# A change to a kernel

A Trainium2 kernel in raw Bass. Each change is traced through the code before it is run; then its result is given, and at the end why.

## The inputs

From the reference program:

~~~python
kernel_name = 'mk_cond_resid_d4_seqx_r4_a2c222'
~~~

The reference program's inputs, by name, type and shape:

~~~text
x: float32 [8, 512, 256]
cond_1024: float32 [8, 256]
L0_cond_W1: float32 [256, 256]
L0_cond_b1: float32 [256]
L0_cond_W2: float32 [256, 256]
L0_cond_b2: float32 [256]
L1_cond_router_W: float32 [512, 8]
L1_cond_router_bias: float32 [8]
L1_cond_w1: float32 [256, 512]
L1_cond_w3: float32 [256, 512]
L1_cond_w2: float32 [512, 256]
L1_cond_W1e: float32 [8, 256, 256]
L1_cond_W2e: float32 [8, 256, 256]
L2_cond_Wx: float32 [256, 1024]
L2_cond_Wh: float32 [256, 1024]
L2_cond_b: float32 [1024]
L3_cond_W: float32 [256, 512]
L3_cond_b: float32 [256]
L3_cond_alpha: float32 [256]
~~~

## The kernel

This version passes the check below. Parts that the changes do not touch are left out, as marked.

~~~python
from contextlib import ExitStack
import numpy as np
import concourse.bass as bass
from concourse import mybir
F32, F16, BF16, U32 = mybir.dt.float32, mybir.dt.float16, mybir.dt.bfloat16, mybir.dt.uint32
ALU = mybir.AluOpType
ACT = mybir.ActivationFunctionType
AX = mybir.AxisListType
B, T, D = 8, 512, 256
P = 128
KD = D // P
STEPS = 16
TOK = STEPS * B
CHUNKS = T // STEPS
PART = STEPS // 2
PTOK = PART * B
PARTS = T // PART
HS, HE, E = 512, 256, 8
HB = KD * B
SCALE = 256.0
SHARED = 2
UNITS = SHARED + E
SUMS = UNITS - 1
ROUTE = 15
LAG = PART + 2
IG_TILES, FO_TILES = (0, 1, 6, 7), (2, 3, 4, 5)
TILES = [("ig", j) for j in range(4)] + [("fo", j) for j in range(4)]
FIRST_UP = STEPS + PART - 1
def base(c):
    return STEPS * c - FIRST_UP
PIECES = {
    -14: [("router",)],
    -1: [("up", 0, 0, 0, 3)],
    0: [("up", 0, 0, 3, 6), ("up", 0, 1), ("up", 0, 2), ("up", 0, 3)],
    2: [("up", 1, 0), ("up", 1, 1), ("up", 1, 2, 0, 3)],
    3: [("up", 1, 2, 3, 6), ("up", 1, 3), ("up", 2, 0), ("up", 2, 1)],
    4: [("down", 0, 0)],
    5: [("down", 0, 1), ("up", 3, 0)],
    6: [("up", 3, 1), ("down", 1, 0), ("down", 1, 1)],
    7: [("down", 2, 0), ("down", 2, 1), ("up", 4, 0)],
    8: [("up", 4, 1), ("down", 3, 0), ("down", 3, 1)],
    9: [("up", 5, 0), ("up", 5, 1)],
    10: [("down", 4, 0), ("down", 4, 1), ("up", 6, 0)],
    11: [("up", 6, 1), ("down", 5, 0), ("down", 5, 1)],
    12: [("up", 7, 0), ("up", 7, 1), ("down", 6, 0)],
    13: [("down", 6, 1), ("up", 8, 0), ("up", 8, 1)],
    14: [("down", 7, 0), ("down", 7, 1), ("up", 9, 0, 0, 5)],
    15: [("up", 9, 0, 5, 6), ("up", 9, 1), ("down", 8, 0), ("down", 8, 1)],
    17: [("down", 9, 0), ("down", 9, 1)],
    18: [("turn",)],
    20: [("gate", 0, 0), ("gate", 0, 1), ("gate", 0, 2), ("gate", 0, 3), ("gate", 0, 4, 0, 2)],
    21: [("gate", 0, 4, 2, 7), ("gate", 0, 5), ("gate", 0, 6)],
    22: [("gate", 0, 7)],
}
for j in range(8):
    PIECES[23 + j] = [("gate", 1, j)] if j < 2 else [("gate", 1, j, 0, 5)] if j == 2 else \
        [("gate", 1, j - 1, 5, 7), ("gate", 1, j, 0, 5 if j < 7 else 7)]
ORDER = {"gate": 0, "up": 1, "down": 2, "first gate": 3, "turn": 4, "router": 5}
UP_END = {0: 0, 1: 3, 2: 4, 3: 6, 4: 8, 5: 9, 6: 11, 7: 12, 8: 13, 9: 15}
GLU_LATE_AT = (1, 4)
HID_HI_LATE_AT = (2, 5)
HID_EARLY_AT, HID_LATE_AT = {1: 5}, {0: 3}
SUM_EARLY_AT = {2: 8, 3: 9, 4: 11, 5: 12, 6: 14, 8: 16, 9: 18}
SUM_LATE_AT = {1: 7, 7: 15}
HID_LO_EARLY_AT = {0: 4, 1: 6}
HID_LO_LATE_AT = {2: 6, 3: 8, 4: 9, 5: 10, 6: 12, 7: 13, 8: 14, 9: 16}
X1_AT, X1_SPLIT_AT, LOGITS_AT, POW_AT, ROUTING_AT = -19, -15, -13, -10, -9
X2_AT, X2_LOW_AT = 19, (19, 20)
Z_AFTER, SCAN_INPUTS_AFTER, Y_AFTER = PART, LAG, LAG + PART + 3
WARM_FROM = base(CHUNKS - 1) + 15
SPARE = {15: 2, 17: 0, 19: 18, 16: 18, 20: 3, 21: 8}
BEGIN, END = base(0) + X1_AT, T - PART + Y_AFTER + 1
FIRST = BEGIN - 1
GLU_SPLIT_AT, GLU_DOWN_SPLIT_AT = (FIRST, base(0) - 12), (2, 4)
UP_SPLIT_AT = (-10, 2, 3, 4, 6, 7, 9, 10)
DOWN_SPLIT_AT = (5, 6, 8, 9, 10, 12, 13, 15)
def live(s):
    return [(c, s - base(c)) for c in range(CHUNKS) if X1_AT <= s - base(c) <= 30]
def part_at(s, after):
    p, more = divmod(s - after, PART)
    return p if more == 0 and 0 <= p < PARTS else None
def wait(eng, sem, count):
    if count > 0:
        eng.wait_ge(sem, count)
def build(nc, x, cond, vec_cols, L0_W1, L0_W2, router_W, router_b, w1, w3, w2, W1e, W2e,
          Wx, Wh, bias_rows, L3_W, out):
    with ExitStack() as ctx:
        def sb(name, shape, dt=F32):
            return ctx.enter_context(nc.sbuf_tensor(name, shape, dt))
        def pb(name, shape):
            return ctx.enter_context(nc.psum_tensor(name, shape, F32))
        def sem(name):
            return ctx.enter_context(nc.semaphore(name))
        def pair(name, shape):
            return sb(name + "_hi", shape, F16), sb(name + "_lo", shape, F16)
        ident = sb("ident", [P, P])
        expert_row = sb("expert_row", [P, E])
        euler = sb("euler", [P, E])
        NB = 5 * KD
        pick = sb("pick", [P, NB], BF16)
        pick_tok = sb("pick_tok", [P, NB, PTOK], BF16)
        gateW1 = sb("gateW1", [P, KD, D])
        gateW2 = sb("gateW2", [P, KD, D])
        vecs = sb("vecs", [P, 3, KD])
        routerW = sb("routerW", [P, 2 * KD, E])
        router_bias = sb("router_bias", [P, E])
# ... lines 107 to 116 left out
        Wx_p, Wh_p = pair("Wx", [P, KD, 4 * D]), pair("Wh", [P, KD, 4 * D])
        router_p = pair("router", [P, KD, E])
        leak_p = pair("leakW", [P, 2 * KD, D])
        keep = sb("keep", [P, KD])
# ... lines 121 to 129 left out
        cond2 = sb("cond2", [P, KD, B])
        cond_tok = sb("cond_tok", [P, KD, STEPS, B])
        pre = sb("pre", [P, 2, KD, B])
        sig = sb("sig", [P, 2, KD, B])
# ... lines 134 to 162 left out
        norm = sb("norm", [P, 1])
        even = sb("even", [P, 1])
        evened = sb("evened", [P, E])
        combine = sb("combine", [P, 2, E])
        gate_sums = sb("gate_sums", [P, 2, 4 * HB])
        cell_gates = sb("cell_gates", [P, 2, 5 * HB])
        parts = sb("parts", [P, 2, HB])
        tanh_c = sb("tanh_c", [P, HB])
        h_both = sb("h_both", [P, 2, KD, 2, B], F16)
        h2 = sb("h2", [P, 2, KD, PART, B])
        s_add = sb("s_add", [P, 2, PART, B, KD, 2])
        s_turn = sb("s_turn", [P, B, KD, 2])
        s_links = sb("s_links", [P, B, KD, 2])
        z_of = [s_add[:, r, :, :, :, 0].rearrange("p t b k -> p k (t b)") for r in range(2)]
        s_pre = s_links[:, :, :, 1].rearrange("p b k -> p k b")
        leaked = sb("leaked", [P, KD, B])
        s_both = sb("s_both", [P, 2, KD, 2, B], F16)
        s_sums = sb("s_sums", [P, KD * B])
        s_hist = sb("s_hist", [P, 2, KD, PART, B])
        y = sb("y", [P, 2, KD, PART, B])
        ig_ps = [pb(f"ig_ps{r}", [P, 2, 4, PTOK]) for r in range(2)]
        fo_ps = [pb(f"fo_ps{r}", [P, 2, 4, PTOK]) for r in range(2)]
        up_ps = [pb(f"up_ps{r}", [P, 4, TOK]) for r in range(2)]
        tok_ps = pb("tok_ps", [P, 512])
        scan_ps = pb("scan_ps", [P, 2, KD, PTOK])
        w_cond, w_gate, w_vecs, w_bias = sem("w_cond"), sem("w_gate"), sem("w_vecs"), sem("w_bias")
        w_router = sem("w_router")
        w_glu, w_glu_down = sem("w_glu"), sem("w_glu_down")
        w_up, w_down = [sem(f"w_up{n}") for n in range(4)], [sem(f"w_down{n}") for n in range(4)]
        w_x, w_h, w_leak = sem("w_x"), sem("w_h"), sem("w_leak")
        w_high, w_low = sem("w_high"), sem("w_low")
        x_here = [sem("x_here0"), sem("x_here1")]
        y_stored = [sem("y_stored0"), sem("y_stored1")]
        consts = sem("consts")
        chain = sem("chain")
        gate_ps_ready, gate_pre, gate_tanh_ready = sem("gate_ps_ready"), sem("gate_pre"), sem("gate_tanh_ready")
        gate_hid, cond_tok_ready, cond_ps_ready = sem("gate_hid"), sem("cond_tok_ready"), sem("cond_ps_ready")
        two_ready = sem("two_ready")
        pick_ready, pick_tok_ready = sem("pick_ready"), sem("pick_tok_ready")
        bias_chain = sem("bias_chain")
        x1_ready, x1_high, x1_low = sem("x1_ready"), sem("x1_high"), sem("x1_low")
        x2_ready, x2_high, x2_low = sem("x2_ready"), sem("x2_high"), sem("x2_low")
        router_done, logits_ready, exp_ready = sem("router_done"), sem("logits_ready"), sem("exp_ready")
        route = sem("route")
        up_done = sem("up_done")
        tanh_ready, glu_half, glu_done = sem("tanh_ready"), sem("glu_half"), sem("glu_done")
        gelu_done, hid_ready = sem("gelu_done"), sem("hid_ready")
        down_done, sum_done, sum_turned = sem("down_done"), sem("sum_done"), sem("sum_turned")
        inputs_done = sem("inputs_done")
        f_done, ig_done, o_done = sem("f_done"), sem("ig_done"), sem("o_done")
        f_summed, ig_summed, o_summed = sem("f_summed"), sem("ig_summed"), sem("o_summed")
        igf_act = sem("igf_act")
        parts_done, cell_done, tanh_done = sem("parts_done"), sem("cell_done"), sem("tanh_done")
        hi_ready, h2_ready, lo_ready = sem("hi_ready"), sem("h2_ready"), sem("lo_ready")
# ... lines 217 to 222 left out
        G = 3 * D
        every = slice(None)
        SPLITS = [("router", router_p, every, every, routerW[:, 0:KD], SCALE, (w_router, 16), FIRST)]
        for q in range(SHARED):
            cols, tiles = slice(2 * P * q, 2 * P * (q + 1)), slice(2 * q, 2 * (q + 1))
            SPLITS += [(f"w1_{q}", w1_p, every, cols, w1_sb, SCALE, (w_glu, 32), GLU_SPLIT_AT[q]),
                       (f"w3_{q}", w3_p, every, cols, w3_sb, SCALE, (w_glu, 32), GLU_SPLIT_AT[q]),
                       (f"w2_{q}", w2_p, tiles, every, w2_sb, SCALE, (w_glu_down, 16), base(0) + GLU_DOWN_SPLIT_AT[q])]
        for e in range(E):
            tiles = slice(KD * e, KD * (e + 1))
            SPLITS += [(f"W1e_{e}", W1e_p, tiles, every, W1e_sb, SCALE, (w_up[e // 2], 16), base(0) + UP_SPLIT_AT[e]),
                       (f"W2e_{e}", W2e_p, tiles, every, W2e_sb, SCALE, (w_down[e // 2], 16),
                        base(0) + DOWN_SPLIT_AT[e])]
        for gate in range(4):
            cols, double = slice(D * gate, D * (gate + 1)), 2 if D * gate == G else 1
            SPLITS += [(f"Wx_{gate}", Wx_p, every, cols, Wx_sb, double * SCALE, (w_x, 16), base(0) + 16 + gate),
                       (f"Wh_{gate}", Wh_p, every, cols, Wh_sb, double * SCALE / 2, (w_h, 16), base(0) + 20 + gate // 2)]
        for n in range(2):
            tiles = slice(KD * n, KD * (n + 1))
            SPLITS += [(("Ws", "Wz")[n], leak_p, tiles, every, leakW, SCALE, (w_leak, 16), 3 + 2 * n)]
        SPLITS.sort(key=lambda split: split[-1])
        def split_count(name):
            return [split[0] for split in SPLITS].index(name) + 1
        def splits_at(s):
            for n, (_, (hi, lo), mid, cols, src, factor, arrival, when) in enumerate(SPLITS):
                if when == s:
                    yield n + 1, src[:, mid, cols], hi[:, mid, cols], lo[:, mid, cols], factor, arrival
        def hid_free(eng, c, q):
            wait(eng, down_done, UNITS * c + q - 2)
        block = ctx.enter_context(nc.Block())
        @block.sync
        def _(sp):
            def load(dst, src, s):
                sp.dma_start(dst, src).then_inc(s, 16)
            def load_x(c):
                wait(sp, x1_ready, c - 1)
                sp.dma_start(x_in[:, c % 2], x[:, :, TOK * c:TOK * (c + 1)]).then_inc(x_here[c % 2], 16)
# ... lines 260 to 273 left out
            for s in range(BEGIN, END + 1):
                for c, v in live(s):
                    if v == X1_AT + 1 and c + 2 < CHUNKS:
                        load_x(c + 2)
                p = part_at(s, Y_AFTER + 1)
                if p is not None:
                    sp.wait_ge(y_ready, KD * (p + 1))
                    sp.dma_start(out[:, :, PTOK * p:PTOK * (p + 1)], y[:, p % 2].rearrange("p k t b -> p k (t b)"))\
# ... lines 282 to 285 left out
        def _(pool):
            pool.memset(ident[:, :], 0.0).then_inc(consts, 1)
            pool.wait_ge(consts, 1)
            pool.affine_select(out=ident[:, :], in_=ident[:, :], compare_op=ALU.not_equal, fill=1.0,
                               base=0, pattern=[[-1, P]], channel_multiplier=1).then_inc(consts, 1)
            pool.iota(expert_row[:, :], pattern=[[1, E]], base=0, channel_multiplier=0,
                      allow_small_or_imprecise_dtypes=True).then_inc(consts, 1)
            pool.memset(euler[:, :], float(np.e)).then_inc(consts, 1)
            pool.memset(bias_parts[:, :], 0.0).then_inc(consts, 1)
            pool.memset(cell_gates[:, 0, 3 * HB:4 * HB], 0.0).then_inc(consts, 1)
            pool.memset(s_turn[:, :, :, :], 0.0).then_inc(consts, 1)
            pool.wait_ge(chain, CH_STATE)
# ... lines 298 to 305 left out
                def link(ins):
                    links[0] += 1
                    ins.then_inc(bias_chain, 1)
                    pool.wait_ge(bias_chain, links[0])
# ... lines 310 to 322 left out
            def behind_h(s):
                if 0 <= s < T - 1:
                    pool.wait_ge(lo_ready, s + 2)
            def behind_s_lo(scan):
                if 0 <= scan < T - 1:
                    pool.wait_ge(s_lo_ready, scan + 2)
            def add_leaked(scan):
                add = s_add[:, scan // PART % 2, scan % PART].rearrange("p b k n -> p k b n")
                pool.wait_ge(z_ready, scan // PART + 1)
                pool.wait_ge(leaked_ready, scan + 1)
                pool.tensor_tensor(add[:, :, :, 1], add[:, :, :, 0], leaked[:, :, :], ALU.add).then_inc(add_ready, 1)
            for s in range(BEGIN, END + 1):
# ... lines 335 to 354 left out
                p = part_at(s, Z_AFTER)
                if p is not None:
                    pool.wait_ge(z_high, p + 1)
                    behind_h(s)
                    pool.tensor_tensor(z_p[1][:, :, :], z_of[p % 2], z_p[0][:, :, :], ALU.subtract).then_inc(z_split, 1)
                for k in range(KD):
                    p = part_at(s, Y_AFTER + k)
                    if p is not None:
                        wait(pool, y_stored[p % 2], 16 * (p // 2))
                        pool.wait_ge(s_hist_ready, PART * (p + 1))
                        behind_h(s)
                        pool.tensor_tensor(y[:, p % 2, k].rearrange("p t b -> p (t b)"), z_of[p % 2][:, k],
                                           s_hist[:, p % 2, k].rearrange("p t b -> p (t b)"), ALU.add)\
                            .then_inc(y_ready, 1)
                for c, v in live(s):
                    if v == POW_AT:
                        pool.wait_ge(logits_ready, c + 1)
# ... lines 372 to 381 left out
        def _(act):
            def load(dst, src, s):
                act.dma_start(dst, src).then_inc(s, 16)
# ... lines 385 to 389 left out
            def split_high(s):
                for _, src, hi, _, factor, arrival in splits_at(s):
                    act.wait_ge(*arrival)
                    act.activation(hi, src, ACT.Copy, scale=factor).then_inc(w_high, 1)
            act.wait_ge(consts, CONSTS)
            act.activation(table_in[:, :], cell_gates[:, 0, 3 * HB:3 * HB + 1], ACT.Gelu)
            for n in range(2):
                act.wait_ge(gate_pre, KD * (n + 1))
                act.activation(sig[:, n], pre[:, n], ACT.Tanh, scale=0.5).then_inc(gate_tanh_ready, 1)
                if n == 0:
                    split_high(FIRST)
            def gelu(s, to):
                for c, v in live(s):
                    for q in range(SHARED, UNITS):
                        if v == UP_END[q] + 1:
                            r, sums = (UNITS * c + q) % 3, up_ps[q % 2][:, 0:2, :].rearrange("p a n -> p (a n)")
                            act.wait_ge(up_done, UNITS * c + q + 1)
                            hid_free(act, c, q)
                            if to == 0:
                                act.activation(hid_p[0][:, r], sums, ACT.Gelu, scale=1.0 / SCALE)
                            else:
                                act.activation(hid[:, r], sums, ACT.Gelu, scale=1.0 / SCALE).then_inc(gelu_done, 1)
            def next_state(scan):
                if not 0 <= scan < T:
                    return
                act.wait_ge(s_pre_done, scan + 1)
                if scan < T - 1:
                    act.activation(s_both[:, (scan + 1) % 2, :, 0, :], s_pre, ACT.Tanh, scale=0.5).then_inc(s_hi_ready, 1)
                act.activation(s_hist[:, scan // PART % 2, :, scan % PART, :], s_pre, ACT.Tanh, scale=0.5)\
                   .then_inc(s_hist_ready, 1)
            for s in range(BEGIN, END + 1):
                scan = s - LAG
                gelu(s, 0)
                next_state(scan - 1)
                split_high(s)
                gelu(s, 1)
                for c, v in live(s):
                    if v == X1_SPLIT_AT:
                        act.wait_ge(x1_ready, c + 1)
                        act.activation(x1_p[0][:, c % 2], x1T[:, c % 3], ACT.Copy).then_inc(x1_high, 1)
                    for q in range(SHARED):
                        if v == UP_END[q] + 1:
                            act.wait_ge(up_done, UNITS * c + q + 1)
                            act.activation(gate_tanh[:, q, :], up_ps[q][:, 0:2, :].rearrange("p a n -> p (a n)"),
                                           ACT.Tanh, scale=0.5 / SCALE).then_inc(tanh_ready, 1)
                    if v == X2_AT:
                        wait(act, inputs_done, c)
                        for half in range(2):
                            toks = slice(PTOK * half, PTOK * (half + 1))
                            act.wait_ge(x2_ready, 2 * c + half + 1)
                            act.activation(x2_p[0][:, :, toks], x2T[:, c % 2, :, toks], ACT.Copy).then_inc(x2_high, 1)
                if 0 <= s < T:
                    now, then = cell_gates[:, s % 2], cell_gates[:, (s + 1) % 2]
                    act.wait_ge(ig_summed, s + 1)
                    act.activation(now[:, 0:3 * HB], gate_sums[:, s % 2, 0:3 * HB], ACT.Tanh, scale=0.5 / SCALE)\
                       .then_inc(igf_act, 1)
                p = part_at(s, Z_AFTER)
                if p is not None:
                    wait(act, scan_in_done, p)
                    act.wait_ge(z_ready, p + 1)
                    act.activation(z_p[0][:, :, :], z_of[p % 2], ACT.Copy).then_inc(z_high, 1)
                if 0 <= s < T:
                    act.wait_ge(o_summed, s + 1)
                    act.activation(now[:, 4 * HB:5 * HB], gate_sums[:, s % 2, 3 * HB:4 * HB], ACT.Tanh,
                                   scale=0.5 / SCALE)
                    act.wait_ge(cell_done, s + 1)
                    act.activation(tanh_c[:, :], then[:, 3 * HB:4 * HB], ACT.Tanh, scale=0.5).then_inc(tanh_done, 1)
                if 0 <= scan < T:
                    act.wait_ge(s_summed, scan + 1)
                    act.activation(s_turn[:, :, :, 1].rearrange("p b k -> p k b"),
                                   s_sums[:, :].rearrange("p (k b) -> p k b", b=B), ACT.Tanh, scale=0.5 / SCALE).then_inc(s_sig, 1)
        @block.vector
        def _(dve):
            links = [0]
            def link(ins):
                links[0] += 1
                ins.then_inc(chain, 1)
                dve.wait_ge(chain, links[0])
            def split_low(s):
                for count, src, hi, lo, factor, arrival in splits_at(s):
                    dve.wait_ge(*arrival)
                    dve.wait_ge(w_high, count)
                    dve.scalar_tensor_tensor(out=lo, in0=src, scalar=factor, in1=hi, op0=ALU.mult,
                                             op1=ALU.subtract).then_inc(w_low, 1)
# ... lines 474 to 477 left out
            for k in range(KD):
                dve.tensor_copy(cond_tok[:, k], condT[:, k].unsqueeze(1).broadcast_to([P, STEPS, B]))\
                   .then_inc(cond_tok_ready, 1)
            dve.wait_ge(w_vecs, 16 * 2)
# ... lines 482 to 490 left out
            for n in range(2):
                dve.wait_ge(gate_ps_ready, n + 1)
                for o in range(KD):
                    dve.tensor_scalar(pre[:, n, o], tok_ps[:, HB * n + B * o:HB * n + B * (o + 1)],
                                      (1.0, 0.5)[n], vecs[:, n, o:o + 1], ALU.mult, ALU.add).then_inc(gate_pre, 1)
                dve.wait_ge(gate_tanh_ready, n + 1)
                if n == 0:
# ... lines 498 to 502 left out
                    split_low(FIRST)
                else:
                    dve.tensor_scalar(two_plus_gate[:, :, :], sig[:, 1], 0.5, 2.5, ALU.mult, ALU.add)\
                       .then_inc(two_ready, 1)
            def routing(c, u):
                def after(n):
                    dve.wait_ge(route, ROUTE * c + n)
                if u == 0:
                    dve.wait_ge(exp_ready, c + 1)
                    dve.tensor_scalar(exp_plus[:, :], exp_neg[:, :], 1.0, None, ALU.add).then_inc(route, 1)
                if u == 1:
                    after(1)
                    dve.reciprocal(scores[:, :], exp_plus[:, :]).then_inc(route, 1)
                if u == 2:
                    after(2)
                    dve.tensor_tensor(biased[:, :], scores[:, :], router_bias[:, :], ALU.add).then_inc(route, 1)
                if u == 3:
                    after(3)
                    dve.tensor_copy(took_wait[:, :], biased[:, 0:1])
                    dve.max(out=best[:, :], in_=biased[:, :]).then_inc(route, 1)
                if u == 4:
                    after(4)
                    dve.tensor_copy(took_wait[:, :], best[:, 0:1])
                    dve.max_index(best_at[:, :], best[:, :], biased[:, :]).then_inc(route, 1)
                if u == 5:
                    after(5)
                    dve.tensor_copy(best_atf[:, :], best_at[:, 0:2]).then_inc(route, 1)
                if u == 6:
                    after(6)
                    dve.tensor_scalar(is_first[:, :], expert_row[:, :], best_atf[:, 0:1], None,
                                      ALU.is_equal).then_inc(route, 1)
                if u == 7:
                    after(7)
                    dve.scalar_tensor_tensor(out=chosen[:, :], in0=expert_row[:, :], scalar=best_atf[:, 1:2],
                                             in1=is_first[:, :], op0=ALU.is_equal, op1=ALU.add).then_inc(route, 1)
                if u == 8:
                    after(8)
                    dve.scalar_tensor_tensor(out=chosen_scores[:, :], in0=scores[:, :], scalar=1.0,
                                             in1=chosen[:, :], op0=ALU.mult, op1=ALU.mult,
                                             accum_out=denom[:, :]).then_inc(route, 1)
                if u == 9:
                    after(9)
                    dve.tensor_scalar(denom_eps[:, :], denom[:, :], 1e-9, None, ALU.add).then_inc(route, 1)
                if u == 10:
                    dve.tensor_scalar(even[:, :], denom[:, :], 1e-9, 0.5, ALU.is_le, ALU.mult).then_inc(route, 1)
                if u == 11:
                    after(10)
                    dve.reciprocal(recip[:, :], denom_eps[:, :]).then_inc(route, 1)
                if u == 12:
                    after(11)
                    dve.tensor_scalar(evened[:, :], chosen[:, :], even[:, 0:1], None, ALU.mult).then_inc(route, 1)
                if u == 13:
                    after(12)
                    dve.scalar_tensor_tensor(out=norm[:, :], in0=denom[:, :], scalar=1e-9, in1=recip[:, :],
                                             op0=ALU.is_gt, op1=ALU.mult).then_inc(route, 1)
                if u == 14:
                    after(14)
                    dve.scalar_tensor_tensor(out=combine[:, c % 2, :], in0=chosen_scores[:, :],
                                             scalar=norm[:, 0:1], in1=evened[:, :], op0=ALU.mult, op1=ALU.add)\
                       .then_inc(route, 1)
# ... lines 563 to 575 left out
            def glu(c, q):
                dve.wait_ge(tanh_ready, SHARED * c + q + 1)
                dve.scalar_tensor_tensor(out=glu_tmp[:, q, :], in0=gate_tanh[:, q, :], scalar=1.0,
                                         in1=up_ps[q][:, 0:2, :].rearrange("p a n -> p (a n)"),
                                         op0=ALU.add, op1=ALU.mult).then_inc(glu_half, 1)
            def glu_hid(c, q, to):
                dve.wait_ge(glu_half, SHARED * c + q + 1)
                hid_free(dve, c, q)
                return dve.scalar_tensor_tensor(out=to[:, (UNITS * c + q) % 3], in0=glu_tmp[:, q, :],
                                                scalar=0.5 / SCALE ** 2,
                                                in1=up_ps[q][:, 2:4, :].rearrange("p a n -> p (a n)"),
                                                op0=ALU.mult, op1=ALU.mult)
            def hid_low(c, q):
                r = (UNITS * c + q) % 3
                if q < SHARED:
                    dve.wait_ge(glu_done, 2 * (SHARED * c + q + 1))
                else:
                    dve.wait_ge(gelu_done, E * c + q - SHARED + 1)
                dve.tensor_tensor(hid_p[1][:, r], hid[:, r], hid_p[0][:, r], ALU.subtract).then_inc(hid_ready, 1)
            def early(s):
                split_low(s)
                p = part_at(s, Z_AFTER)
                if p is not None:
                    c, half = p // 2, p % 2
                    dve.wait_ge(h2_ready, PART * (p + 1))
                    dve.wait_ge(x2_ready, 2 * c + half + 1)
                    wait(dve, y_ready, KD * (p - 1))
                    dve.scalar_tensor_tensor(
                        out=z_of[p % 2], in0=h2[:, p % 2].rearrange("p k t b -> p k (t b)"), scalar=0.5,
                        in1=x2T[:, c % 2, :, PTOK * half:PTOK * (half + 1)], op0=ALU.mult, op1=ALU.add)\
                        .then_inc(z_ready, 1)
                for c, v in live(s):
                    if v == X2_AT:
                        dve.wait_ge(sum_turned, c + 1)
                        dve.wait_ge(router_done, min(c + 3, CHUNKS))
                        sums = tok_ps[:, D:2 * D].rearrange("p (k n) -> p k n", k=KD)
                        for half in range(2):
                            toks = slice(PTOK * half, PTOK * (half + 1))
                            dve.scalar_tensor_tensor(out=x2T[:, c % 2, :, toks], in0=sums[:, :, toks],
                                                     scalar=1.0 / (3.0 * SCALE), in1=x1T[:, c % 3, :, toks],
                                                     op0=ALU.mult, op1=ALU.add).then_inc(x2_ready, 1)
                    for q in SUM_EARLY_AT:
                        if v == SUM_EARLY_AT[q]:
                            sum_unit(c, q)
                    if v == X1_AT:
# ... lines 621 to 623 left out
                        dve.tensor_tensor(x1T[:, c % 3].rearrange("p k (t b) -> p k t b", b=B),
                                          x_in[:, c % 2].rearrange("p k (t b) -> p k t b", b=B),
                                          two_plus_gate[:, :, :].unsqueeze(2).broadcast_to([P, KD, STEPS, B]),
                                          ALU.mult).then_inc(x1_ready, 1)
                    if v == X1_SPLIT_AT and c == 0:
                        dve.wait_ge(x1_high, 1)
                        dve.tensor_tensor(x1_p[1][:, 0], x1T[:, 0], x1_p[0][:, 0], ALU.subtract).then_inc(x1_low, KD)
# ... lines 631 to 636 left out
            def late(s):
                for c, v in live(s):
                    for q in SUM_LATE_AT:
                        if v == SUM_LATE_AT[q]:
                            sum_unit(c, q)
                    for q in range(SHARED):
                        if v == HID_HI_LATE_AT[q] and (c, q) != (0, 0):
                            glu_hid(c, q, hid_p[0]).then_inc(glu_done, 1)
                        if v == GLU_LATE_AT[q]:
                            glu(c, q)
                    if c == 0 and v == GLU_LATE_AT[0]:
                        glu_hid(0, 0, hid_p[0]).then_inc(glu_done, 1)
                        glu_hid(0, 0, hid).then_inc(glu_done, 1)
                    for q in HID_LATE_AT:
                        if v == HID_LATE_AT[q] and (c, q) != (0, 0):
                            glu_hid(c, q, hid).then_inc(glu_done, 1)
                    for q in HID_LO_LATE_AT:
                        if v == HID_LO_LATE_AT[q]:
                            hid_low(c, q)
            def route_step(s):
                for c, v in live(s):
                    if v == LOGITS_AT:
                        dve.wait_ge(router_done, c + 1)
                        dve.scalar_tensor_tensor(out=neg_logits[:, :], in0=tok_ps[:, 0:E], scalar=-1.0 / SCALE,
                                                 in1=cond_logits[:, :], op0=ALU.mult, op1=ALU.subtract)\
                           .then_inc(logits_ready, 1)
                    if ROUTING_AT <= v < ROUTING_AT + ROUTE:
                        routing(c, v - ROUTING_AT)
            def summed(to, ps, tiles, s):
                at = s % PART * B
                return dve.tensor_reduce(gate_sums[:, s % 2, to].rearrange("p (j b) -> p j b", b=B),
                                         ps[:, :, tiles, at:at + B].rearrange("p a j b -> p j b a"), AX.X, ALU.add)
            for s in range(BEGIN, END + 1):
                scan = s - LAG
                early(s)
                if 0 <= s < T:
                    half = s // PART % 2
                    now, then = cell_gates[:, s % 2], cell_gates[:, (s + 1) % 2]
                    dve.wait_ge(f_done, s + 1)
                    summed(slice(2 * HB, 3 * HB), fo_ps[half], slice(0, 2), s).then_inc(f_summed, 1)
                if 0 <= scan - 1 < T - 1:
                    dve.wait_ge(s_hist_ready, scan)
                    dve.tensor_tensor(s_both[:, scan % 2, :, 1, :],
                                      s_hist[:, (scan - 1) // PART % 2, :, (scan - 1) % PART, :],
                                      s_both[:, scan % 2, :, 0, :], ALU.subtract).then_inc(s_lo_ready, 1)
                if 0 <= s < T:
                    dve.wait_ge(ig_done, s + 1)
                    summed(slice(0, 2 * HB), ig_ps[half], slice(0, 4), s).then_inc(ig_summed, 1)
                late(s)
                if 0 <= s < T:
                    pairs = now[:, 0:4 * HB].rearrange("p (a x) -> p a x", a=2)
                    dve.wait_ge(igf_act, s + 1)
                    dve.scalar_tensor_tensor(out=parts[:, :, :], in0=pairs[:, :, 0:HB], scalar=1.0,
                                             in1=pairs[:, :, HB:2 * HB], op0=ALU.add, op1=ALU.mult)\
                       .then_inc(parts_done, 1)
                    dve.wait_ge(o_done, s + 1)
                    summed(slice(3 * HB, 4 * HB), fo_ps[half], slice(2, 4), s).then_inc(o_summed, 1)
                    dve.wait_ge(parts_done, s + 1)
                    dve.scalar_tensor_tensor(out=then[:, 3 * HB:4 * HB], in0=parts[:, 1], scalar=0.5,
                                             in1=parts[:, 0], op0=ALU.mult, op1=ALU.add).then_inc(cell_done, 1)
                if 0 <= scan < T:
                    s_at = scan % PART * B
                    dve.wait_ge(s_done, scan + 1)
# ... lines 700 to 703 left out
                if 0 <= s < T:
                    o = now[:, 4 * HB:5 * HB].rearrange("p (k b) -> p k b", b=B)
                    tc = tanh_c[:, :].rearrange("p (k b) -> p k b", b=B)
                    h_now = h2[:, s // PART % 2, :, s % PART, :]
# ... lines 708 to 725 left out
        def _(pe):
# ... lines 727 to 734 left out
            for n, w, src in ((0, gateW1, condT), (1, gateW2, hid_gate)):
                if n == 1:
                    pe.wait_ge(gate_hid, 1)
                for o in range(KD):
                    for k in range(KD):
                        at = HB * n + B * o
                        ins = mm(tok_ps[:, at:at + B], w[:, k, P * o:P * (o + 1)], src[:, k, :],
                                 start=(k == 0), stop=(k == KD - 1))
                ins.then_inc(gate_ps_ready, 1)
            def add(to, w, a, start=False):
                return mm(to, w, a, start=start, stop=True, skip_group_check=True)
            def add_split(to, W, a, start=False):
                add(to, W[0], a[0], start=start)
                add(to, W[1], a[0])
                return add(to, W[0], a[1])
            def gate_tile(c, half, n, first=0, end=7):
                which, j = TILES[n]
                ps, tile = (ig_ps, IG_TILES[j]) if which == "ig" else (fo_ps, FO_TILES[j])
                toks, cols = slice(PTOK * half, PTOK * (half + 1)), slice(P * tile, P * (tile + 1))
                to = ps[half][:, 0, j, :]
                if n == 0:
                    if c == 0 and half == 0:
                        pe.wait_ge(bias_chain, BIAS_STEPS)
                        pe.wait_ge(pick_tok_ready, 1)
                        pe.wait_ge(w_low, split_count("Wx_3"))
                    pe.wait_ge(x2_low, 2 * c + half + 1)
                if first == 0:
                    add(to, bias_parts[:, :], pick_tok[:, tile], start=(j == 0))
                products = [(k, w_part, a_part) for k in range(KD) for w_part, a_part in ((0, 0), (1, 0), (0, 1))]
                for k, w_part, a_part in products[max(first - 1, 0):end - 1]:
                    ins = add(to, Wx_p[w_part][:, k, cols], x2_p[a_part][:, k, toks])
                if half == 1 and n == len(TILES) - 1 and end == 7:
                    ins.then_inc(inputs_done, 1)
            def scan_inputs(p, o):
                if o == 0:
                    if p == 0:
                        pe.wait_ge(w_low, len(SPLITS))
                    pe.wait_ge(z_split, p + 1)
                    wait(pe, s_summed, PART * p)
                add(scan_ps[:, 0, o, :], bias_parts[:, :], pick_tok[:, 4 * KD + o], start=(o == 0))
                for k in range(KD):
                    ins = add_split(scan_ps[:, 0, o, :], [w[:, KD + k, P * o:P * (o + 1)] for w in leak_p],
                                    [a[:, k] for a in z_p])
                if o == KD - 1:
                    ins.then_inc(scan_in_done, 1)
            def up(c, q, part, first=0, end=6):
                ps = up_ps[q % 2]
                if part == 0 and first == 0:
                    if q == 0:
                        pe.wait_ge(x1_low, KD * (c + 1))
# ... lines 785 to 787 left out
                    elif q < 2 * SHARED:
                        pe.wait_ge(glu_done, 2 * (SHARED * c + q - 1))
                    else:
                        pe.wait_ge(gelu_done, E * c + q - 3)
                if c == 0 and part % 2 == 0 and first == 0:
                    pe.wait_ge(w_low, split_count(f"w{1 if part == 0 else 3}_{q}" if q < SHARED
                                                  else f"W1e_{q - SHARED}"))
                products = [(k, w_part, a_part) for k in range(KD) for w_part, a_part in ((0, 0), (1, 0), (0, 1))]
                for n, (k, w_part, a_part) in list(enumerate(products))[first:end]:
                    if q < SHARED:
                        at = 2 * P * q + P * (part % 2)
                        W = (w1_p, w3_p)[part // 2][w_part][:, k, at:at + P]
                    else:
                        W = W1e_p[w_part][:, KD * (q - SHARED) + k, P * part:P * (part + 1)]
                    ins = add(ps[:, part, :], W, x1_p[a_part][:, c % 2, k], start=(part == 0 and n == 0))
                if part == (3 if q < SHARED else 1) and end == 6:
                    ins.then_inc(up_done, 1)
            def down(c, q, part):
                if part == 0:
                    pe.wait_ge(hid_ready, UNITS * c + q + 1)
                    if q == 0:
                        wait(pe, x2_ready, 2 * c)
                        pe.wait_ge(logits_ready, min(c + 2, CHUNKS))
                    elif q >= SHARED:
                        pe.wait_ge(sum_done, SUMS * c + q - 1)
                    if c == 0:
                        pe.wait_ge(w_low, split_count(f"w2_{q}" if q < SHARED else f"W2e_{q - SHARED}"))
                W = [w[:, 2 * q + part, :] for w in w2_p] if q < SHARED else \
                    [w[:, 2 * (q - SHARED) + part, :] for w in W2e_p]
                ins = add_split(tok_ps[:, 0:D], [h[:, (UNITS * c + q) % 3, TOK * part:TOK * (part + 1)] for h in hid_p],
                                W, start=(part == 0 and q != 1))
                if part == 1:
                    ins.then_inc(down_done, 1)
            def turn(c):
                pe.wait_ge(sum_done, SUMS * (c + 1))
                for h in range(KD):
                    ins = pe.transpose(tok_ps[:, D + P * h:D + P * (h + 1)], moe_sum[:, P * h:P * (h + 1)], ident[:, :])
                ins.then_inc(sum_turned, 1)
            def router(c):
                pe.wait_ge(x1_low, KD * (c + 1))
                if c == 0:
                    pe.wait_ge(w_low, split_count("router"))
                    pe.wait_ge(two_ready, 1)
                for h in range(KD):
                    for x_part, w_part in ((0, 0), (0, 1), (1, 0)):
                        ins = add(tok_ps[:, 0:E], x1_p[x_part][:, c % 2, h], router_p[w_part][:, h],
                                  start=(h == 0 and x_part == w_part))
                ins.then_inc(router_done, 1)
            def fill_pieces(s):
                pieces = [(ORDER["first gate" if v in (20, 25) else piece[0]], c, piece)
                          for c, v in live(s) for piece in PIECES.get(v, [])]
                return sorted(pieces, key=lambda one: one[0])
            def spare_matmuls(s):
                pe.wait_ge(gelu_done, E * CHUNKS - 1)
                v = s - base(CHUNKS - 1)
                count = SPARE.get(v, 8 if part_at(s, SCAN_INPUTS_AFTER) is not None else 15 if v <= 30 else 18)
                if s >= T:
                    count = 12
                for n in range(count):
                    add(up_ps[0][:, n % 4, :], W1e_p[0][:, n % KD, P * (n % 2):P * (n % 2 + 1)],
                        x1_p[0][:, (CHUNKS - 1) % 2, n % KD], start=True)
            def fill(pieces):
                for _, c, piece in pieces:
                    if piece[0] == "gate":
                        gate_tile(c, *piece[1:])
                    elif piece[0] == "up":
                        up(c, *piece[1:])
                    elif piece[0] == "down":
                        down(c, *piece[1:])
                    elif piece[0] == "turn":
                        turn(c)
                    else:
                        router(c)
            for s in range(BEGIN, END + 1):
                scan = s - LAG
                if 0 <= s < T:
                    if s == 0:
                        pe.wait_ge(w_low, split_count("Wh_3"))
                    half, at, h = s // PART % 2, s % PART * B, h_both[:, s % 2]
                    def low_weights(ps, j, tile):
                        for k in range(KD):
                            add(ps[half][:, 0, j, at:at + B], Wh_p[1][:, k, P * tile:P * (tile + 1)], h[:, k, 0, :])
                    def high_weights(ps, j, tile):
                        for k in range(KD):
                            ins = add(ps[half][:, :, j, at:at + B], Wh_p[0][:, k, P * tile:P * (tile + 1)], h[:, k])
                        return ins
                    pe.wait_ge(hi_ready, s + 1)
                    for j in range(2):
                        low_weights(fo_ps, j, FO_TILES[j])
                    for j in range(4):
                        low_weights(ig_ps, j, IG_TILES[j])
                    pe.wait_ge(lo_ready, s + 1)
                    for j in range(2):
                        ins = high_weights(fo_ps, j, FO_TILES[j])
                    ins.then_inc(f_done, 1)
                    for j in range(4):
                        ins = high_weights(ig_ps, j, IG_TILES[j])
                    ins.then_inc(ig_done, 1)
                p = part_at(s, SCAN_INPUTS_AFTER)
                def scan_low():
                    pe.wait_ge(s_hi_ready, scan + 1)
                    for o in range(KD):
                        for k in range(KD):
                            add(scan_ps[:, 0, o, s_at:s_at + B], leak_p[1][:, k, P * o:P * (o + 1)],
                                s_both[:, scan % 2, k, 0, :])
                s_at = scan % PART * B
                pieces = fill_pieces(s)
                if p is not None:
                    scan_inputs(p, 0)
                elif 0 <= scan < T:
                    scan_low()
                if 0 <= s < T:
                    if p is None:
                        ahead = 2 if [piece[0] for _, _, piece in pieces[:2]] == ["gate", "gate"] else 1
                        fill(pieces[:ahead])
                        pieces = pieces[ahead:]
                    pe.wait_ge(f_summed, s + 1)
                    for j in range(2, 4):
                        low_weights(fo_ps, j, FO_TILES[j])
                    for j in range(2, 4):
                        ins = high_weights(fo_ps, j, FO_TILES[j])
                    ins.then_inc(o_done, 1)
                if p is not None:
                    scan_inputs(p, 1)
                    scan_low()
                if 0 <= scan < T:
                    pe.wait_ge(s_lo_ready, scan + 1)
                    for o in range(KD):
                        for k in range(KD):
                            ins = add(scan_ps[:, :, o, s_at:s_at + B], leak_p[0][:, k, P * o:P * (o + 1)],
                                      s_both[:, scan % 2, k])
                    ins.then_inc(s_done, 1)
                fill(pieces)
                if WARM_FROM <= s < T - 1 + LAG:
                    spare_matmuls(s)
CONSTS = 7
CH_STATE = 3
BIAS_STEPS = 10
def kernel(**inputs):
    import concourse.bacc as bacc
    from concourse.bass_utils import run_bass_kernel_spmd
    def rows(a):
        return np.ascontiguousarray(np.asarray(a))
    lstm_b, leak_b = rows(inputs["L2_cond_b"]).reshape(8, P), rows(inputs["L3_cond_b"]).reshape(KD, P)
    bias_rows = np.zeros((P, P), np.float32)
    for row in (0, 32, 64):
        bias_rows[row:row + 8], bias_rows[row + 8:row + 8 + KD] = lstm_b, leak_b
    laid = [
        ("x", rows(inputs["x"]).reshape(B, T, KD, P).transpose(3, 2, 1, 0).reshape(P, KD, T * B)),
        ("cond", rows(inputs["cond_1024"]).T),
        ("vec_cols", np.stack([rows(inputs[name]).reshape(KD, P).T
                               for name in ("L0_cond_b1", "L0_cond_b2", "L3_cond_alpha")], axis=1)),
        ("L0_W1", rows(inputs["L0_cond_W1"]).T),
        ("L0_W2", rows(inputs["L0_cond_W2"]).T),
        ("router_W", inputs["L1_cond_router_W"]),
        ("router_b", inputs["L1_cond_router_bias"]),
        ("w1", inputs["L1_cond_w1"]),
# ... lines 945 to 955 left out
    for name, a in laid:
        a = rows(a)
        arrays[name + "_dram"] = a
        args.append(nc.dram_tensor(name + "_dram", a.shape, mybir.dt.from_np(a.dtype), kind="ExternalInput").ap())
    out = nc.dram_tensor("out_dram", (P, KD, T * B), F32, kind="ExternalOutput").ap()
    build(nc, *args, out)
    got = run_bass_kernel_spmd(nc, [arrays], core_ids=[0]).results[0]["out_dram"]
    return np.ascontiguousarray(got.reshape(P, KD, T, B).transpose(3, 2, 1, 0).reshape(B, T, D))
~~~

## The check

Each version is built for the chip and then run in the instruction-level simulator with its race detector on. The run must end, and the outputs must be finite and agree with the reference within bounds. A version can fail by a data race, a semaphore race, a deadlock, NaN or inf, wrong values, a read of memory that it has not written, or a refusal by the build. The simulator fills memory that was never written with NaN and refuses most reads of bytes that still belong to an earlier tile.

## Change 1, to the kernel above

~~~diff
--- before.py
+++ after.py
@@ -55,6 +55,7 @@
 for j in range(8):
     PIECES[23 + j] = [("gate", 1, j)] if j < 2 else [("gate", 1, j, 0, 5)] if j == 2 else \
         [("gate", 1, j - 1, 5, 7), ("gate", 1, j, 0, 5 if j < 7 else 7)]
+TOK_BANK = ("down", "turn", "router")
 ORDER = {"gate": 0, "up": 1, "down": 2, "first gate": 3, "turn": 4, "router": 5}
 UP_END = {0: 0, 1: 3, 2: 4, 3: 6, 4: 8, 5: 9, 6: 11, 7: 12, 8: 13, 9: 15}
 GLU_LATE_AT = (1, 4)
@@ -79,6 +80,8 @@
 def part_at(s, after):
     p, more = divmod(s - after, PART)
     return p if more == 0 and 0 <= p < PARTS else None
+def sums_in_psum(s):
+    return (s - base(0)) % STEPS != 4
 def wait(eng, sem, count):
     if count > 0:
         eng.wait_ge(sem, count)
@@ -184,6 +187,9 @@
         fo_ps = [pb(f"fo_ps{r}", [P, 2, 4, PTOK]) for r in range(2)]
         up_ps = [pb(f"up_ps{r}", [P, 4, TOK]) for r in range(2)]
         tok_ps = pb("tok_ps", [P, 512])
+        igf_ps = tok_ps[:, D:D + 3 * HB]
+        def igf_sums(s):
+            return igf_ps if sums_in_psum(s) else gate_sums[:, s % 2, 0:3 * HB]
         scan_ps = pb("scan_ps", [P, 2, KD, PTOK])
         w_cond, w_gate, w_vecs, w_bias = sem("w_cond"), sem("w_gate"), sem("w_vecs"), sem("w_bias")
         w_router = sem("w_router")
@@ -441,7 +447,7 @@
                 if 0 <= s < T:
                     now, then = cell_gates[:, s % 2], cell_gates[:, (s + 1) % 2]
                     act.wait_ge(ig_summed, s + 1)
-                    act.activation(now[:, 0:3 * HB], gate_sums[:, s % 2, 0:3 * HB], ACT.Tanh, scale=0.5 / SCALE)\
+                    act.activation(now[:, 0:3 * HB], igf_sums(s), ACT.Tanh, scale=0.5 / SCALE)\
                        .then_inc(igf_act, 1)
                 p = part_at(s, Z_AFTER)
                 if p is not None:
@@ -664,7 +670,8 @@
                         routing(c, v - ROUTING_AT)
             def summed(to, ps, tiles, s):
                 at = s % PART * B
-                return dve.tensor_reduce(gate_sums[:, s % 2, to].rearrange("p (j b) -> p j b", b=B),
+                sums = gate_sums[:, s % 2, to] if to.stop > 3 * HB else igf_sums(s)[:, to]
+                return dve.tensor_reduce(sums.rearrange("p (j b) -> p j b", b=B),
                                          ps[:, :, tiles, at:at + B].rearrange("p a j b -> p j b a"), AX.X, ALU.add)
             for s in range(BEGIN, END + 1):
                 scan = s - LAG
@@ -846,8 +853,10 @@
                 for n in range(count):
                     add(up_ps[0][:, n % 4, :], W1e_p[0][:, n % KD, P * (n % 2):P * (n % 2 + 1)],
                         x1_p[0][:, (CHUNKS - 1) % 2, n % KD], start=True)
-            def fill(pieces):
+            def fill(s, pieces):
                 for _, c, piece in pieces:
+                    if piece[0] in TOK_BANK and 0 <= s < T and sums_in_psum(s):
+                        pe.wait_ge(igf_act, s + 1)
                     if piece[0] == "gate":
                         gate_tile(c, *piece[1:])
                     elif piece[0] == "up":
@@ -899,7 +908,9 @@
                 if 0 <= s < T:
                     if p is None:
                         ahead = 2 if [piece[0] for _, _, piece in pieces[:2]] == ["gate", "gate"] else 1
-                        fill(pieces[:ahead])
+                        if sums_in_psum(s) and pieces and pieces[0][2][0] in TOK_BANK:
+                            ahead = 0
+                        fill(s, pieces[:ahead])
                         pieces = pieces[ahead:]
                     pe.wait_ge(f_summed, s + 1)
                     for j in range(2, 4):
@@ -917,7 +928,7 @@
                             ins = add(scan_ps[:, :, o, s_at:s_at + B], leak_p[0][:, k, P * o:P * (o + 1)],
                                       s_both[:, scan % 2, k])
                     ins.then_inc(s_done, 1)
-                fill(pieces)
+                fill(s, pieces)
                 if WARM_FROM <= s < T - 1 + LAG:
                     spare_matmuls(s)
 CONSTS = 7
~~~

### Trace

1. The hunks, in order.
   - `TOK_BANK` names the pieces that write `tok_ps`: down, turn and router.
   - `sums_in_psum(s)` is false only where `(s - base(0)) % 16 == 4`.
   - `igf_ps = tok_ps[:, D:D + 3 * HB]` is columns 256 to 303 of the `tok_ps` bank. `igf_sums(s)` gives that, or the old `gate_sums` slot.
   - The ACT tanh of the i, g and f gates reads `igf_sums(s)`.
   - `summed` writes there for f and ig. The o sums stay in `gate_sums`.
   - `fill(s, pieces)` adds `pe.wait_ge(igf_act, s + 1)` before tok-bank pieces when 0 <= s < T and the sums are in PSUM.
   - `ahead = 0` when the first piece is a tok-bank piece on such a step. Both `fill` calls pass `s`.

2. Shapes and legality. HB = 2*8 = 16, so 3*HB = 48 fp32 columns. `tok_ps` is [128, 512] fp32, which is 2048 bytes or one whole bank.
   - The f slice is 32:48 and the ig slice is 0:32. For o, `to.stop` = 64 > 48, so it keeps `gate_sums`.
   - The Trainium skill's PSUM page lets VectorE write 4-byte dtypes to PSUM, with at most one PSUM tensor input. The reduce has one input, and ScalarE may read PSUM. The operands are legal.
   - All 48 columns are written before ACT's read, because `ig_summed` follows the f sum on the same DVE queue.

3. Can step s+1's sums overwrite `igf_ps` before ACT has read step s? `igf_ps` has one slot where `gate_sums` had two. DVE in step s runs `dve.wait_ge(igf_act, s + 1)` before `parts`, ahead of step s+1's f sum. At s = 0 the wait is for 1, at s = 100 for 101. The single slot is protected.

4. Can PE write the bank while DVE writes the sums or ACT reads them?
   - The f sum of step s waits `f_done >= s + 1`. That increment sits on a matmul issued after all pieces of step s-1, and the skill says MATMULs complete in program order. Earlier tok pieces are therefore finished.
   - Within step s, a tok piece waits `igf_act >= s + 1`, which follows both sums and the read.
   - On the exempt step, for example s = base(0)+20 = -23+20 = -3 (outside 0..T-1) and then s = 13, the sums live in SBUF and tok pieces need no wait. Step 14's sums wait `f_done >= 15`, after them.
   - Pieces at s < 0 precede the first `f_done`. PE against both other engines is closed.

5. Does the new PE wait close a cycle?
   - `igf_act >= s+1` needs `ig_summed`, then `ig_done`, which PE issues earlier in the same step.
   - DVE before the ig sum runs `early(s)`. Its early sums read units whose downs were in earlier steps: unit 2 at v=8 with down at 7, unit 9 at 18 with down at 17. X2 at 19 needs turn and router at 18.
   - ACT before the tanh runs `gelu` at UP_END+1. Its `hid_free` count for q=9 at v=16 needs down 6, issued by v=13.
   - `o_done` is issued before the trailing fill. The leading fill cannot hold a waiting tok piece: a first tok piece gives `ahead = 0`, and two pieces go ahead only if both are gates. No cycle appears.

6. Do the sums destroy turn's result? Turn writes columns 256 to 511 at v=18, after `igf_act` of that step. X2 reads them in `early` at v=19, before the f sum of v=19 on the same queue. For the last chunk, base(31) = 473, so turn is at s=491 and X2 at 492. The values survive.
   - DVE writes neither set nor clear `has_written`, and down accumulates only in columns 0 to 255. A `start=True` clears bits, not data. The wrong-values suspicion finds nothing here.

7. The remaining pair is ACT against DVE on the `tok_ps` bank. Which DVE instructions touch that bank between `ig_summed` and `igf_act`?
   - The order in the DVE loop is: ig sum `.then_inc(ig_summed, 1)`, then `late(s)`, then `dve.wait_ge(igf_act, s + 1)`.
   - `late` calls `sum_unit(c, q)` from `SUM_LATE_AT = {1: 7, 7: 15}`. The body of `sum_unit` is left out, so its exact operands are not visible.
   - Printed lines show what it must consume: `down` writes `tok_ps[:, 0:D]`, a following down waits `sum_done`, and `turn` reads `moe_sum` after `sum_done`. The unit sums therefore read `tok_ps` columns 0 to 255 on DVE.

8. Numbers for that place. For c = 2, base is 9, so v=7 is s = 16, where (16+23) % 16 = 7 and the sums are in PSUM. For v=15, s = 24 and the residue is 15, in PSUM too.
   - At s = 16 DVE increments `ig_summed` to 17. ACT may then read `tok_ps[:, 256:304]`. DVE goes straight on to unit 1's sum, whose down ended at v=6, so nothing need hold it. Its wait for `igf_act >= 17` comes after that sum.
   - No printed semaphore orders the two reads. The columns are disjoint, but bank and all four quadrants are shared.

9. Is read against read a fault? The Trainium skill's PSUM page says that ScalarE read with VectorE read in one bank and quadrant raises `PSUM_COLLISION`, disjoint columns included, and returns wrong data. In the parent, ACT read SBUF here, so `late` was free of it. A checker that counts only pairs with a write would let it through; the printed code does not settle that.

10. Other DVE users of the bank. Early sums and X2 run in step s after DVE passed `igf_act >= s` in step s-1, and before ACT's next permission. The call of `route_step` is in left-out lines, so its place is not judged. `glu` reads `up_ps`, another bank. Only the two late sums are exposed.

11. Weighing. Data order, capacity, legality and liveness hold. The exposed place is the late unit sum at v=7 and v=15, against ACT's new PSUM read of the same bank, once each per chunk. The forecast is a PSUM bank conflict, with real doubt over whether two reads are counted. If they are not, the version should pass.

Verdict before the run: it fails with a data race (chance of passing: 46 in 100).

### Result

The version failed with a data race.

~~~text
PsumBankConflict: PSUM bank conflict (core 0): Activation READ(tok_ps) and the earlier DVE READ(tok_ps) both use PSUM bank 6, partitions 0-31, and nothing orders them: the earlier instruction is DVE instruction #128 and engine Activation is only synchronized with DVE instructions through #127.
Prior Instruction I-12037 : DVE TensorCopy wait:S[down_done]>=12 out=[dt.float32@moe_sum_set:[[256, 128], [1, 256]]] in=[dt.float32@tok_ps_set:[[512, 128], [1, 256]]]  update:S[sum_done]++1
Current Instruction I-4110 : ACT Activation wait:S[ig_summed]>=1 out=[dt.float32@cell_gates_set:[[160, 128], [1, 48]]] in=[dt.float32@tok_ps_set+256:[[512, 128], [1, 48]], 0, 0.001953125, 0] func=ActivationFunctionType.Tanh  update:S[igf_act]++1
~~~

## Trying a fix

Steps 7 to 9 found it. The message shows s = 0: `ig_summed>=1` on ACT, and `down_done>=12`, which is c = 1, q = 1 at v = 7. DVE #128, that late copy, shares bank 6; ACT is ordered only through #127. `late` needs `igf_act` first.

~~~diff
--- before.py
+++ after.py
@@ -645,4 +645,6 @@
                     for q in SUM_LATE_AT:
                         if v == SUM_LATE_AT[q]:
+                            if 0 <= s < T and sums_in_psum(s):
+                                dve.wait_ge(igf_act, s + 1)
                             sum_unit(c, q)
                     for q in range(SHARED):
~~~

Both late sums, at v = 7 and v = 15, now follow ACT's read, and the next step's ig sum holds back ACT's next one. A cycle is the main risk, but ACT needs nothing from this step's `late` before `igf_act`, and the downs waiting for `sum_done` stand in the trailing fill. The count s + 1 matches the later wait. The left-out `route_step` call, likely after the `igf_act` wait, keeps some doubt over a hidden conflict. Chance of passing: 87 in 100.

The patched version failed with a data race.

~~~text
RaceCondition: Single-core race (core 0)
WRITE(tok_ps) without proper synchronization with prior op READ(tok_ps) which is DVE instruction #263, but this WRITE is only synchronized with DVE instructions through #262.
Prior Instruction I-12310 : DVE TensorScalarPtr wait:S[router_done]>=4 out=[dt.float32@x2T_set+256:[[512, 128], [128, 2], [1, 64]]] in=[dt.float32@tok_ps_set+256:[[512, 128], [128, 2], [1, 64]], 0.0013020833333333333, dt.float32@x1T_set+256:[[768, 128], [128, 2], [1, 64]]] op0=AluOpType.mult reverse0=False op1=AluOpType.add reverse1=False apply_transpose=False is_tensor_scalar_addr=False is_scalar_tensor_tensor=True is_tensor_tensor_scan=False negate_second_output=False  update:S[x2_ready]++1
[cut]
~~~

### A second try, on top of the first

The first fault is gone; another that it hid now shows. DVE #263 reads `tok_ps+256` with `router_done>=4` and writes `x2T_set+256`: the first half of X2 for c = 1, at s = -7 + 19 = 12. The writer's operands are cut. PE writes no `tok_ps` piece at residue 3, so the writer is DVE's next sum, the f sum into columns 288 to 303, inside the columns 256 to 319 that #263 reads. It waits only for `f_done`, which covers DVE through #262, the step before. Queue order does not complete the read. The change's `igf_ps` set this off; the sums went to SBUF before. The repair must wait for both X2 halves, count 2 * (c + 1), before any sum. No other printed DVE read touches columns 256 to 303.

~~~diff
--- before.py
+++ after.py
@@ -621,4 +621,5 @@
                                                      scalar=1.0 / (3.0 * SCALE), in1=x1T[:, c % 3, :, toks],
                                                      op0=ALU.mult, op1=ALU.add).then_inc(x2_ready, 1)
+                        dve.wait_ge(x2_ready, 2 * (c + 1))
                     for q in SUM_EARLY_AT:
                         if v == SUM_EARLY_AT[q]:
~~~

The wait holds the f and ig sums behind both reads, since DVE itself gives `x2_ready` its 2 * (c + 1) increments just before; it cannot deadlock and closes every chunk alike. PE's next `tok_ps` piece, at residue 4, already waits for `x2_ready`. What remains is the left-out `route_step` call: chunk 3's logits read also falls at s = 12 and would meet ACT's read if it stood before the `igf_act` wait, which seems unlikely. Chance of passing: 86 in 100.

The patched version passed the check.

The pass confirms both waits together on this check; the patched version was not run on a chip. They cure both faults. Late unit sums no longer overlap ACT's gate read. The second cause's "must wait for both X2 halves" is too much: half 1 reads columns 320 to 383 and 448 to 511, outside the sums, so 2 * c + 1 would do. `route_step`'s place was guessed from left-out lines; the pass fits it. The second writer's line is cut from the message, so the f sum was inferred from the printed code; that a wait on DVE alone passed fits it.

## Why change 1 failed

The Trainium skill's PSUM page decides the first fault: a ScalarE read with a VectorE read in one bank and quadrant is a `PSUM_COLLISION` with wrong data, disjoint columns included. Before the change ACT read `gate_sums` in SBUF here, so `late(s)` could stand before the `igf_act` wait. A chip would be harmed whenever the reads overlap in time (not run here).

The second fault has its own rule: for the check, a DVE write over bytes that an earlier DVE instruction reads needs a wait that covers that read or an explicit drain between them, since queue order does not stand for its completion. Before the change the f and ig sums went to `gate_sums`, which X2 does not read. What a chip would do with this second pair is not shown by the runs.

The trace in hindsight. The forecast was right on the first fault. Step 7 decided it: `late(s)` stands between `ig_summed` and the `igf_act` wait. Step 8's s = 16 for chunk 2 is sound, though the message's first case is chunk 1.

Step 11 is false in "once each per chunk": chunk 0 has base -23, so its late sums fall at s = -16 and -8, before any ACT read; 31 of the 32 chunks are exposed. Its claim that data order holds is false too, by the check's rule for the pair of step 6.

The result settles step 9's doubt: the checker counts read against read. Step 7 inferred the left-out `sum_unit`, and the first message confirms its TensorCopy from `tok_ps`. Step 10 left `route_step` unjudged, because its call is in left-out lines.

Step 6 missed the second fault. It took "on the same queue" as enough between X2's read and the f sum, and the first try's run refused that.

To carry over. When an operand moves from SBUF into a PSUM bank that another engine already uses, list every access to that bank between the producer's signal and the consumer's acknowledgement, reads and disjoint columns included, since two engines' reads in one bank and quadrant collide too when they overlap in time. Then look for reads of the same columns by the writing engine itself: the check wants a wait or an explicit drain there, not queue order alone.
